# Cross-attention with residual, then a quantised gated feed-forward block

A Trainium2 kernel in raw Bass, and a series of changes to it. Each change is traced through the code, then its result is given.

The kernel handles 4096 tokens as eight groups (`NG`) of four 128-token tiles. The Tensor engine transposes `X`, multiplies it by a matrix `M` built from the query weights, the key weights and the context, and applies the softmax probabilities to `V`; ScalarE takes the exponentials, VectorE does statistics and residuals, and GpSimd does the normalising and the rounding of the weights. The feed-forward weights are rounded in blocks, transposed and split into fp16 high and low parts, and gate and up products are parked in DRAM while global maxima are found. Later sweeps form the integer product and `down` multiplies it by `WD` in two sets of four PSUM banks. Buffers in `big`, `small` and `ps` are reused by hand, and every hand-over between engines or DMAs is ordered by a named counting semaphore.

## The inputs

The reference program's inputs, by name, type and shape:

~~~text
x: float32 [2, 2048, 512]
ctx_1024: float32 [2, 128, 512]
L0_xattn_Wq: float32 [512, 512]
L0_xattn_Wkv: float32 [512, 1024]
L0_ffn_w_gate: float32 [1536, 512]
L0_ffn_w_up: float32 [1536, 512]
L0_ffn_w_down: float32 [512, 1536]
~~~

## The kernel

This version passes the check below. Parts that the changes do not touch are left out, as marked.

~~~python
from contextlib import ExitStack
import concourse.bass as bass
from concourse import mybir
P = 128
B, S, D = 2, 2048, 512
KV = 128
I = 1536
T = B * S
EPS = 1e-5
QMAX = 32767.0
TINY = 1e-12
BLK = 32
NG = T // 512
TI = 4
KC = D // P
OC = I // P
UPG = OC // 2
NU = NG * UPG
GPB = NG // B
UW = 1024
NBLK = OC * D // BLK
SCALE = float(D) ** -0.5
ROUND = 12582912.0
PV_LAG = TI + 3
X2_LAG = PV_LAG + 1
H_LAG = X2_LAG + TI + 3
W_SLOT = NG * TI + 4
WTOP = 2048.0
# ... lines 29 to 33 left out
ALU = mybir.AluOpType
ACT = mybir.ActivationFunctionType
AX = mybir.AxisListType
RMAX = bass.bass_isa.ReduceOp.max
def need(eng, sem, value):
    if isinstance(value, int) and value <= 0:
        return
    eng.wait_ge(sem, value)
def build(nc, x, ctx_in, wq_in, wkv_in, wg_in, wu_in, wd_in, out):
    x_v = x.rearrange("b (p j i) d -> b j p (i d)", p=P, j=GPB, i=TI)
    out_v = out.rearrange("b (p j i) d -> b j p (i d)", p=P, j=GPB, i=TI)
    gate_d = nc.dram_tensor("gate_park", [NU, P, UW], F32).ap()
    up_d = nc.dram_tensor("up_park", [NU, P, UW], F32).ap()
    x2_d = nc.dram_tensor("x2_park", [NG, P, TI * D], F32).ap()
    wd_d = nc.dram_tensor("wdown_park", [P, 12288], F16).ap()
    with ExitStack() as stack:
        def sem(name):
            return stack.enter_context(nc.semaphore(name))
        big = stack.enter_context(nc.sbuf_tensor("big", [P, 51200], F32))
        small = stack.enter_context(nc.sbuf_tensor("small", [P, 1840], F32))
        ps = stack.enter_context(nc.psum_tensor("ps", [P, 8, 512], F32))
        def part(start, words):
            return big[:, start:start + words]
        def cut(start, words):
            return small[:, start:start + words]
        X = part(0, 16384).rearrange("p (g i d) -> p g i d", g=NG, i=TI)
        XT = part(0, 16384).bitcast(F16).rearrange("p (g l k t) -> p g l k t", g=NG, l=2, k=KC)
        OT = part(0, 12288).bitcast(F16).rearrange("p (s l c t) -> p s l c t", s=2, l=2, c=OC)
# ... lines 62 to 65 left out
        HT = part(HT0, 16384).rearrange("p (g k t) -> p g k t", g=NG, k=KC)
# ... lines 67 to 69 left out
        KT = part(HT0 + 6144, 1024).rearrange("p (k s) -> p k s", k=KC)
        wkv = part(HT0 + 8192, 4096).rearrange("p (k n) -> p k n", k=KC)
        wqT = part(HT0 + 12288, 2048).rearrange("p (k n) -> p k n", k=KC)
        wq = part(HT0 + 14336, 2048).rearrange("p (k n) -> p k n", k=KC)
        gate_out = part(HT0, 2048).rearrange("p (s w) -> p s w", s=2)
        wd_prep = part(HT0 + 2048, 6144).bitcast(F16).rearrange("p (l c n) -> p l c n", l=2, c=OC)
        WG = part(32768, 6144).bitcast(F16).rearrange("p (l k o) -> p l k o", l=2, k=KC)
        WN = part(38912, 6144)
        U0 = 45056
        WU = part(U0, 6144).bitcast(F16).rearrange("p (l k o) -> p l k o", l=2, k=KC)
        WD = part(U0, 6144).bitcast(F16).rearrange("p (l c n) -> p l c n", l=2, c=OC)
        M = part(U0, 1024).rearrange("p (k b s) -> p k b s", k=KC, b=B)
        V = part(U0 + 1024, 1024).bitcast(F16).rearrange("p (l b d) -> p l b d", l=2, b=B)
# ... lines 83 to 87 left out
        Q = part(HT0, 24576).bitcast(I16).rearrange("p (u w) -> p u w", u=NU)
        up_out = part(40960, 2048).rearrange("p (s w) -> p s w", s=2)
        AHEAD = 4
# ... lines 91 to 93 left out
        def gate_in(j, late):
            return sweep_own[:, j] if j < 2 else (sweep_late if late else sweep_early)[:, j - 2]
        def spare(v, k):
            return part((None, 0, 3072, 4096)[v // 12] + 512 * k, 512)
        def sig_int(v):
            return sigq if v % 2 == 0 or v < 12 else spare(v, 0).bitcast(U16)
        def magnitude(v):
            if v < 12:
                return aq[:, v % 2]
            return aq[:, v % 3] if v % 3 < 2 else spare(v, 1).bitcast(I16)
# ... lines 104 to 107 left out
        x2_in = part(43008, 2048).rearrange("p (s w) -> p s w", s=2)
        bn = cut(0, 192).rearrange("p (n s) -> p n s", n=32)
        ve = cut(256, 32)
        rs1 = cut(288, 32)
        nmax = cut(320, 32)
        rsum = cut(352, 32)
        rinv = cut(384, 32)
        negm = cut(416, 32)
        xsum = cut(192, 32)
        ssq = cut(224, 32)
        rs2 = cut(448, 32)
        ve1 = cut(1504, 32)
        smax = cut(480, 32)
        mv = cut(1800, 16).rearrange("p (n s) -> p n s", n=8)
        wmean = cut(1816, 4)
        half = cut(512, 32)
        bmax = cut(544, 192)
        binv = cut(736, 192)
        bscl = cut(928, 192)
        ident = cut(1120, 128)
        squares = cut(1248, 256).bitcast(mybir.dt.bfloat16)
        aq = cut(0, 1024).bitcast(I16).rearrange("p (s w) -> p s w", s=2)
        sigq = cut(1024, 512).bitcast(U16)
        hcol = cut(1544, 32)
        gcol = cut(1544, 48)
        ucol = cut(1592, 48)
        scol = cut(1640, 2)
        ocol = cut(1688, 21)
        sc = cut(1736, 64)
        names = ("hmx hall gmx gall umx uall smx sall omx oall wmx0 wall0 wmx1 wall1 wmx2 wall2 "
                 "pw0 pw1 pw2 rpw xs xinv fg gt gsc grc ginv fu usc uinv ut urc st ssc sinv src su ot osc "
                 "oinv orc oo fin vmx vall vg vs vinv").split()
        col = {n: sc[:, k:k + 1] for k, n in enumerate(names)}
        x_ld = [sem(f"x_ld{g}") for g in range(NG)]
        ctx_ld, wq_ld, wk_ld, wv_ld = sem("ctx_ld"), sem("wq_ld"), sem("wk_ld"), sem("wv_ld")
        wg_ld = [sem("wg_ld0"), sem("wg_ld1")]
        wn_ld = {m: sem(f"wn_ld{m}") for m in (1, 2)}
        consts = sem("consts")
        pro_mm, pro_ev, pro_c = sem("pro_mm"), sem("pro_ev"), sem("pro_c")
        ve1_d, rs1_d = sem("ve1_d"), sem("rs1_d")
        xt_mm, xt_ev, sc_mm, nmax_d, exp_d = sem("xt_mm"), sem("xt_ev"), sem("sc_mm"), sem("nmax_d"), sem("exp_d")
        smax_d, rinv_d = sem("smax_d"), sem("rinv_d")
        pt_mm, pt_ev, av_mm, x2_d_s = sem("pt_mm"), sem("pt_ev"), sem("av_mm"), sem("x2_done")
        bn1_d, mv1_d, negm_d, ssq_d, ve2_d, rs2_d, h2_d = (sem(n) for n in
                                                           ("bn1_d", "mv1_d", "negm_d", "ssq_d", "ve2_d", "rs2_d", "h2_d"))
        v_d, plo_d = sem("v_d"), sem("plo_d")
        ht_mm, ht_ev, hcol_d, x2_st = sem("ht_mm"), sem("ht_ev"), sem("hcol_d"), sem("x2_st")
        w_blk, w_inv, w_rnd, w_deq = sem("w_blk"), sem("w_inv"), sem("w_rnd"), sem("w_deq")
        wt_mm, wt_hi, wt_lo, wd_st = sem("wt_mm"), sem("wt_hi"), sem("wt_lo"), sem("wd_st")
        wd_ld = [sem("wd_ld0"), sem("wd_ld1")]
        link = sem("link")
        col_max, col_all = sem("col_max"), sem("col_all")
        xinv_d, hq_d, hhi_d, hlo_d = sem("xinv_d"), sem("hq_d"), sem("hhi_d"), sem("hlo_d")
        g_mm, g_ev, g_mx = sem("g_mm"), sem("g_ev"), sem("g_mx")
        g_st = [sem("g_st0"), sem("g_st1")]
        u_mm, u_ev, u_mx = sem("u_mm"), sem("u_ev"), sem("u_mx")
        u_st = [sem("u_st0"), sem("u_st1")]
        g_ld = [sem(f"g_ld{j}") for j in range(6)]
        sinv_d, gs_d, si_d = sem("sinv_d"), sem("gs_d"), sem("si_d")
        ginv_d, q_d, aq_d, sig_d, r_d, a_mx, b_d = (sem(n) for n in
                                                  ("ginv_d", "q_d", "aq_d", "sig_d", "r_d", "a_mx", "b_d"))
        uinv_d, au_d, ag_d, pu_d, po_d, o_mx = (sem(n) for n in ("uinv_d", "au_d", "ag_d", "pu_d", "po_d", "o_mx"))
        r5_ld = [sem(f"r5_ld{s}") for s in range(6)]
        r6_ld = [sem(f"r6_ld{s}") for s in range(4)]
        uq_d, oq_d, ohi_d, olo_d = sem("uq_d"), sem("oq_d"), sem("ohi_d"), sem("olo_d")
        dn_mm, fin_d = sem("dn_mm"), sem("fin_d")
        x2_ld = [sem("x2_ld0"), sem("x2_ld1")]
        out_st = [sem("out_st0"), sem("out_st1")]
        block = stack.enter_context(nc.Block())
        def batch(g):
            return g // GPB
        @block.sync
        def _(sp):
            sp.dma_start(ctx_sb, ctx_in.rearrange("b s d -> s b d")).then_inc(ctx_ld, 16)
            sp.dma_start(wq, wq_in.rearrange("(k p) n -> p k n", p=P)).then_inc(wq_ld, 16)
            sp.dma_start(wkv[:, :, 0:D], wkv_in.rearrange("(k p) n -> p k n", p=P)[:, :, 0:D]).then_inc(wk_ld, 16)
            for g in range(NG):
                sp.dma_start(X[:, g].rearrange("p i d -> p (i d)"), x_v[g // GPB, g % GPB]).then_inc(x_ld[g], 16)
                if g == 0:
                    sp.dma_start(wkv[:, :, D:2 * D],
                                 wkv_in.rearrange("(k p) n -> p k n", p=P)[:, :, D:2 * D]).then_inc(wv_ld, 16)
                if g < 2:
                    c = slice(g * OC // 2, (g + 1) * OC // 2)
                    sp.dma_start(WN.rearrange("p (c d) -> p c d", c=OC)[:, c],
                                 wg_in.rearrange("(c p) d -> p c d", p=P)[:, c]).then_inc(wg_ld[g], 16)
            with nc.sync.Fori(0, NG) as g:
                sp.wait_ge(x2_d_s, TI * g + TI)
                sp.dma_start(x2_d[g], X[:, g].rearrange("p i d -> p (i d)")).then_inc(x2_st, 16)
            sp.wait_ge(wt_lo, OC)
            sp.dma_start(WN.rearrange("p (c d) -> p c d", c=OC),
                         wu_in.rearrange("(c p) d -> p c d", p=P)).then_inc(wn_ld[1], 16)
            def park_gate(g):
                for n in range(UPG):
                    sp.wait_ge(g_ev, g * UPG + n + 1)
                    sp.dma_start(gate_d[g * UPG + n], gate_out[:, n % 2]).then_inc(g_st[n % 2], 16)
            with nc.sync.Fori(0, 4) as g:
                park_gate(g)
# ... lines 205 to 211 left out
            def fetch_gate(v, j, late):
                need(sp, a_mx, v - 5)
                sp.dma_start(gate_in(j, late), gate_d[v]).then_inc(g_ld[j], 16)
# ... lines 215 to 219 left out
            def park_up(n, s):
                sp.wait_ge(u_ev, n + 1)
                sp.dma_start(up_d[n], up_out[:, s]).then_inc(u_st[s], 16)
            def group_a(g, last_late):
                for n in range(UPG):
                    park_up(g * UPG + n, n % 2)
                    for k in (2 * n + AHEAD, 2 * n + AHEAD + 1):
                        fetch_gate(12 * g + k, k % 6, last_late and k >= 12)
# ... lines 228 to 233 left out
            with nc.sync.Fori(1, 2) as g:
                group_a(g, False)
            group_a(2, True)
            for n in range(UPG):
                park_up(3 * UPG + n, n % 2)
                for k in (2 * n + AHEAD, 2 * n + AHEAD + 1):
                    if k < 12:
                        fetch_gate(36 + k, k % 6, True)
            with nc.sync.Fori(4, 6) as g:
                for n in range(UPG):
# ... lines 244 to 252 left out
            with nc.sync.Fori(1, NU // 6) as t:
                for s in range(6):
                    sp.wait_ge(o_mx, 6 * t + s - 5)
                    sp.dma_start(ring5[:, s], up_d[6 * t + s]).then_inc(r5_ld[s], 16)
            sp.wait_ge(wd_st, 16)
            sp.wait_ge(u_mm, NU)
            wd_v = wd_d.rearrange("p (l c n) -> p l c n", l=2, c=OC)
            for r in range(2):
                for s in (2 * r, 2 * r + 1):
                    sp.dma_start(ring6[:, s], up_d[s]).then_inc(r6_ld[s], 16)
                c = slice(r * OC // 2, (r + 1) * OC // 2)
                sp.dma_start(WD[:, :, c], wd_v[:, :, c]).then_inc(wd_ld[r], 16)
            sp.wait_ge(x2_st, 16 * NG)
            sp.wait_ge(o_mx, NU)
            def fetch_x2(g, r):
                sp.dma_start(x2_in[:, r], x2_d[g, :, r * UW:(r + 1) * UW]).then_inc(x2_ld[r], 16)
            def store_out(b, j, g, r):
                sp.wait_ge(fin_d, 2 * g + r + 1)
                sp.dma_start(out_v[b, j, :, r * UW:(r + 1) * UW], x2_in[:, r]).then_inc(out_st[r], 16)
            def fetch_up(n, s):
                sp.wait_ge(uq_d, n - 3)
                sp.dma_start(ring6[:, s], up_d[n]).then_inc(r6_ld[s], 16)
# ... lines 275 to 292 left out
                        store_out(batch(g), g % GPB, g, r)
                    for r in range(2):
                        sp.wait_ge(out_st[r], 16 * (g + 1))
                        fetch_x2(g + 1, r)
            for g in range(NG - 2, NG):
                for r in range(2):
                    store_out(g // GPB, g % GPB, g, r)
                if g < NG - 1:
                    for r in range(2):
                        sp.wait_ge(out_st[r], 16 * (g + 1))
                        fetch_x2(g + 1, r)
            for r in range(2):
                sp.wait_ge(out_st[r], 16 * NG)
        @block.gpsimd
        def _(pool):
            nc.gpsimd.memset(ident, 0.0).then_inc(consts, 1)
            nc.gpsimd.memset(half, -0.5).then_inc(consts, 1)
            pool.wait_ge(consts, 1)
            nc.gpsimd.affine_select(out=ident, in_=ident, compare_op=ALU.not_equal, fill=1.0, base=0,
                                    pattern=[[-1, P]], channel_multiplier=1).then_inc(consts, 1)
            pool.wait_ge(consts, 3)
            def rstd1(g):
                r = rs1[:, TI * g:TI * g + TI]
                pool.wait_ge(ve1_d, g + 1)
                nc.gpsimd.tensor_tensor(r, ve1[:, TI * g:TI * g + TI], half[:, TI * g:TI * g + TI],
                                        ALU.pow).then_inc(rs1_d, 1)
                pool.wait_ge(rs1_d, 2 * g + 1)
                nc.gpsimd.tensor_scalar(r, r, SCALE, 1.0, ALU.mult, ALU.mult).then_inc(rs1_d, 1)
            for g in range(2):
                rstd1(g)
            def all_max(k, src, dst):
                pool.wait_ge(col_max, k + 1)
                nc.gpsimd.partition_all_reduce(col[dst], col[src], P, RMAX).then_inc(col_all, 1)
            def quant_weights(at, blocks, base):
                w = WN[:, bass.ds(at * blocks * BLK, blocks * BLK)]
                wb = w.rearrange("p (n e) -> p n e", e=BLK)
                inv = binv[:, bass.ds(at * blocks, blocks)].unsqueeze(2).to_broadcast([P, blocks, BLK])
                scl = bscl[:, bass.ds(at * blocks, blocks)].unsqueeze(2).to_broadcast([P, blocks, BLK])
                nc.gpsimd.tensor_tensor(wb, wb, inv, ALU.mult).then_inc(w_inv, 1)
                pool.wait_ge(w_inv, base + at + 1)
                nc.gpsimd.tensor_scalar(w, w, ROUND, 1.0, ALU.add, ALU.mult).then_inc(w_rnd, 1)
                pool.wait_ge(w_rnd, 2 * base + 2 * at + 1)
                nc.gpsimd.tensor_scalar(w, w, -ROUND, 1.0, ALU.add, ALU.mult).then_inc(w_rnd, 1)
                pool.wait_ge(w_rnd, 2 * base + 2 * at + 2)
                nc.gpsimd.tensor_tensor(wb, wb, scl, ALU.mult).then_inc(w_deq, 1)
            def normalise(g):
                c = bass.ds(TI * g, TI)
                pool.wait_ge(ve2_d, g + 1)
                nc.gpsimd.tensor_tensor(rs2[:, c], ve[:, c], half[:, c], ALU.pow).then_inc(rs2_d, 1)
                pool.wait_ge(rs2_d, g + 1)
                for i in range(TI):
                    need(pool, ht_mm, TI * g + i - 3)
                    nc.gpsimd.tensor_scalar(h2[:, i], X[:, g, i], negm[:, bass.ds(TI * g + i, 1)],
                                            rs2[:, bass.ds(TI * g + i, 1)], ALU.add, ALU.mult).then_inc(h2_d, 1)
            all_max(0, "wmx0", "wall0")
            all_max(1, "vmx", "vall")
            pool.wait_ge(w_blk, 1)
            quant_weights(0, NBLK // 8, 0)
            rstd1(2)
# ... lines 352 to 361 left out
            all_max(3, "wmx1", "wall1")
            pool.wait_ge(w_blk, 2)
            quant_weights(0, NBLK, 8)
            all_max(4, "wmx2", "wall2")
            pool.wait_ge(w_blk, 3)
            quant_weights(0, NBLK, 9)
            all_max(5, "gmx", "gall")
            pool.wait_ge(ginv_d, 1)
            pool.wait_ge(wd_st, 16)
            for s in range(2):
                pool.wait_ge(g_st[s], 16 * NU // 2)
            def gate_int(v):
                pool.wait_ge(g_ld[v % 6], 16 * (v // 6) + 16)
                if v >= 40:
                    pool.wait_ge(a_mx, 36)
                nc.gpsimd.tensor_scalar(Q[:, v], gate_in(v % 6, v >= 36), col["ginv"], 1.0,
                                        ALU.mult, ALU.mult).then_inc(q_d, 1)
            for v in range(NU):
                gate_int(v)
            all_max(6, "smx", "sall")
            pool.wait_ge(sinv_d, 1)
            pool.wait_ge(u_mm, 3 * UPG)
            for v in range(1, NU, 2):
                need(pool, b_d, v - 3)
                nc.gpsimd.tensor_scalar(gate_s[:, v // 2 % 2], Q[:, v], col["sinv"], 1.0,
                                        ALU.mult, ALU.mult).then_inc(gs_d, 1)
                pool.wait_ge(sig_d, NU + v + 1)
                nc.gpsimd.tensor_scalar(gate_in(v % 6, True).bitcast(I32), gate_in(v % 6, True), 65536.0, 1.0,
                                        ALU.mult, ALU.mult).then_inc(si_d, 1)
            all_max(7, "umx", "uall")
            pool.wait_ge(uinv_d, 1)
            for s in range(2):
                pool.wait_ge(u_st[s], 16 * NU // 2)
            for n in range(0, NU, 4):
                pool.wait_ge(r5_ld[n % 6], 16 * (n // 6) + 16)
                need(pool, o_mx, n - 3)
                nc.gpsimd.tensor_scalar(qa5[:, 0], ring5[:, n % 6], col["uinv"], 1.0, ALU.mult, ALU.mult).then_inc(pu_d, 1)
            all_max(8, "omx", "oall")
        @block.tensor
        def _(pe):
            def turn(dst, src):
                return nc.tensor.transpose(dst, src, ident)
            pe.wait_ge(consts, 3)
            pe.wait_ge(ctx_ld, 16)
            for b in range(B):
                for k in range(KC):
                    mm = turn(ps[:, b, k * P:(k + 1) * P], ctx_sb[:, b, k * P:(k + 1) * P])
                mm.then_inc(pro_mm, 1)
            pe.wait_ge(wq_ld, 16)
            for k in range(KC):
                for m in range(KC):
                    mm = turn(ps[:, 4 + k, m * P:(m + 1) * P], wq[:, k, m * P:(m + 1) * P])
                mm.then_inc(pro_mm, 1)
            pe.wait_ge(wk_ld, 16)
            pe.wait_ge(pro_ev, 2)
            for m in range(KC):
                for k in range(KC):
                    mm = nc.tensor.matmul(ps[:, 2 + m // 2, (m % 2) * 256:(m % 2) * 256 + 256],
                                          wkv[:, k, m * P:(m + 1) * P],
                                          ctxT[:, k].rearrange("p b s -> p (b s)"), start=(k == 0), stop=(k == KC - 1))
                if m % 2:
                    mm.then_inc(pro_mm, 1)
            def value(b):
                for k in range(KC):
                    mm = nc.tensor.matmul(ps[:, 4 + b], ctxT[:, k, b], wkv[:, k, D:2 * D],
                                          start=(k == 0), stop=(k == KC - 1))
                mm.then_inc(pro_mm, 1)
            pe.wait_ge(wv_ld, 16)
            pe.wait_ge(pro_ev, 6)
            value(0)
            pe.wait_ge(pro_ev, 8)
            pe.wait_ge(pro_c, 1)
            for h in range(KC):
                for m in range(KC):
                    mm = nc.tensor.matmul(ps[:, 6 + h // 2, (h % 2) * 256:(h % 2) * 256 + 256],
                                          wqT[:, m, h * P:(h + 1) * P], KT[:, m],
                                          start=(m == 0), stop=(m == KC - 1))
# ... lines 439 to 441 left out
            NT = NG * TI
            def turn_x(n):
                if n % TI == 0:
                    pe.wait_ge(x_ld[n // TI], 16)
                need(pe, xt_ev, n - 1)
                for k in range(KC):
                    mm = turn(ps[:, n % 2, k * P:(k + 1) * P], X[:, n // TI, n % TI, k * P:(k + 1) * P])
                mm.then_inc(xt_mm, 1)
            def scores(n):
                g, i = n // TI, n % TI
                if i == 0:
                    need(pe, exp_d, TI * (g - 1))
                pe.wait_ge(xt_ev, n + 1)
                for k in range(KC):
                    mm = nc.tensor.matmul(ps[:, 2 + g % 2, i * P:(i + 1) * P], xTs[:, n % 2, k], M[:, k, batch(g)],
                                          start=(k == 0), stop=(k == KC - 1))
                mm.then_inc(sc_mm, 1)
            def turn_p(g):
                need(pe, plo_d, g)
                for i in range(TI):
                    pe.wait_ge(exp_d, TI * g + i + 1)
                    mm = turn(ps[:, 4, i * P:(i + 1) * P], Pe[:, i])
                mm.then_inc(pt_mm, 1)
            def attend(n):
                if n == 0:
                    pe.wait_ge(v_d, 2)
                pe.wait_ge(plo_d, n // TI + 1)
                need(pe, x2_d_s, n - 1)
                for a, b in ((0, 0), (0, 1), (1, 0)):
                    mm = nc.tensor.matmul(ps[:, 5 + n % 2], PTs[:, n // TI % 2, a, n % TI], V[:, b, batch(n // TI)],
                                          start=(a + b == 0), stop=(a == 1))
                mm.then_inc(av_mm, 1)
            def turn_h(n):
                need(pe, ht_ev, n)
                pe.wait_ge(h2_d, n + 1)
                for k in range(KC):
                    mm = turn(ps[:, 7, k * P:(k + 1) * P], h2[:, n % 4, k * P:(k + 1) * P])
                mm.then_inc(ht_mm, 1)
            def turn_weights(m, c, bank, gap):
                if c == 0:
                    pe.wait_ge(w_deq, 8 + m)
                if c >= gap:
                    pe.wait_ge(wt_lo, m * OC + c - gap + 1)
                for k in range(KC):
                    at = k * I + c * P if m == 2 else c * D + k * P
                    mm = turn(ps[:, bank, k * P:(k + 1) * P], WN[:, at:at + P])
                mm.then_inc(wt_mm, 1)
# ... lines 489 to 506 left out
            def unit(w, g, n, done):
                for j in range(2):
                    o = (2 * n + j) * P
                    for k in range(KC):
                        if done is g_mm and isinstance(g, int) and g + n + j == 0:
                            pe.wait_ge(hlo_d, k + 1)
                        for a, b in ((0, 0), (1, 0), (0, 1)):
                            mm = nc.tensor.matmul(ps[:, 2 * (n % 2) + j], w[:, a, k, o:o + P], XT[:, g, b, k],
                                                  start=(k == 0 and a + b == 0), stop=(k == KC - 1 and b == 1))
                mm.then_inc(done, 1)
            def product(w, g, mm_sem, ev_sem, turned=None):
                for n in range(UPG):
                    need(pe, ev_sem, g * UPG + n - 1)
                    unit(w, g, n, mm_sem)
                    if turned is not None:
                        for c in (2 * n, 2 * n + 1):
                            turn_weights(turned, c, 4 + c % 4, 4)
            def gate(g, turned=None):
                if not (isinstance(g, int) and g == 0):
                    pe.wait_ge(hlo_d, g + KC)
                product(WG, g, g_mm, g_ev, turned)
            pe.wait_ge(wt_lo, OC)
            gate(0)
            with nc.tensor.Fori(1, 3) as g:
                gate(g)
            gate(3, 1)
            with nc.tensor.Fori(4, 6) as g:
                gate(g)
            gate(6, 2)
            gate(7)
            pe.wait_ge(wt_lo, 2 * OC)
            pe.wait_ge(g_ev, NU)
            product(WU, 0, u_mm, u_ev)
            with nc.tensor.Fori(1, NG) as g:
                product(WU, g, u_mm, u_ev)
            def down(g, s):
                need(pe, fin_d, 2 * g - 2)
                for n in range(UPG):
                    if s == 0 and isinstance(g, int) and 2 * n == OC // 2:
                        pe.wait_ge(wd_ld[1], 16)
                    pe.wait_ge(olo_d, g * UPG + n + 1)
                    for i in range(TI):
                        for c in (2 * n, 2 * n + 1):
                            for a, b in ((0, 0), (0, 1), (1, 0)):
                                mm = nc.tensor.matmul(ps[:, 4 * s + i], OT[:, s, a, c, i * P:(i + 1) * P], WD[:, b, c],
                                                      start=(c == 0 and a + b == 0), stop=(c == OC - 1 and a == 1))
                        if n == UPG - 1 and i % 2:
                            mm.then_inc(dn_mm, 1)
            pe.wait_ge(wd_ld[0], 16)
            pe.wait_ge(u_ev, NU)
            down(0, 0)
            down(1, 1)
            with nc.tensor.Fori(1, NG // 2) as t:
                for s in range(2):
                    down(2 * t + s, s)
        @block.scalar
        def _(act):
            def copy(dst, src):
                return nc.scalar.activation(dst, src, ACT.Copy)
            for b in range(B):
                act.wait_ge(pro_mm, b + 1)
                copy(ctxT[:, :, b], ps[:, b].rearrange("p (k s) -> p k s", k=KC)).then_inc(pro_ev, 1)
            for k in range(KC):
                act.wait_ge(pro_mm, k + 3)
                copy(wqT[:, :, k * P:(k + 1) * P], ps[:, 4 + k].rearrange("p (m s) -> p m s", m=KC)).then_inc(pro_ev, 1)
# ... lines 572 to 582 left out
            NT = NG * TI
            def take_xT(n):
                act.wait_ge(xt_mm, n + 1)
                need(act, sc_mm, n - 1)
                copy(xTs[:, n % 2], ps[:, n % 2].rearrange("p (k t) -> p k t", k=KC)).then_inc(xt_ev, 1)
            def exps(n):
                g, i = n // TI, n % TI
                act.wait_ge(nmax_d, g + 1)
                need(act, pt_mm, g)
                nc.scalar.activation(Pe[:, i], ps[:, 2 + g % 2, i * P:(i + 1) * P], ACT.Exp, bias=nmax[:, n:n + 1],
                                     scale=rs1[:, n:n + 1], accum_out=rsum[:, n:n + 1]).then_inc(exp_d, 1)
            def take_pT(g):
                act.wait_ge(pt_mm, g + 1)
                need(act, av_mm, TI * (g - 1))
                copy(PTs[:, g % 2, 0], ps[:, 4].rearrange("p (i t) -> p i t", i=TI)).then_inc(pt_ev, 1)
            def spread(n):
                act.wait_ge(negm_d, n + 1)
                need(act, ssq_d, n)
                nc.scalar.activation(squares, X[:, n // TI, n % TI], ACT.Square, bias=negm[:, n:n + 1],
                                     accum_out=ssq[:, n:n + 1]).then_inc(ssq_d, 1)
            def take_hT(n):
                act.wait_ge(ht_mm, n + 1)
                t = (n % TI) * P
                copy(HT[:, n // TI, :, t:t + P], ps[:, 7].rearrange("p (k t) -> p k t", k=KC)).then_inc(ht_ev, 1)
# ... lines 607 to 637 left out
            def h_int(g):
                need(act, hlo_d, g + KC - 2 if g > 1 else 0)
                nc.scalar.activation(hq[:, g % 2], HT[:, g].rearrange("p k t -> p (k t)"), ACT.Copy,
                                     scale=col["xinv"]).then_inc(hq_d, 1)
# ... lines 642 to 662 left out
            def take_up(n, s, first):
                act.wait_ge(u_mm, n + 1)
                if not first:
                    act.wait_ge(u_mx, n - 1)
                    act.wait_ge(u_st[s], 8 * (n - s))
                copy(up_out[:, s], ps[:, 2 * s:2 * s + 2].rearrange("p b w -> p (b w)")).then_inc(u_ev, 1)
            def sweep_a(v):
                act.wait_ge(g_ld[v % 6], 16 * (v // 6) + 16)
                need(act, a_mx, v - 1 if v < 14 else v - 2)
                nc.scalar.activation(magnitude(v), gate_in(v % 6, v >= 36), ACT.Abs, scale=col["ginv"]).then_inc(aq_d, 1)
            def sigmoid(v):
                act.wait_ge(q_d, v + 1)
                act.wait_ge(aq_d, v + 1)
                nc.scalar.activation(gate_in(v % 6, v >= 36), Q[:, v], ACT.Sigmoid, scale=col["gsc"]).then_inc(sig_d, 1)
            def sweep_b(g, k):
                v = 12 * (g - 4) + k
                if isinstance(g, int) and g == 4 and k < 6:
                    act.wait_ge(a_mx, NU - 5 + k)
                else:
                    act.wait_ge(b_d, v - 5)
                nc.scalar.activation(gate_in(k % 6, True), Q[:, v], ACT.Sigmoid, scale=col["gsc"]).then_inc(sig_d, 1)
            def group_b(g):
                for n in range(UPG):
                    sweep_b(g, 2 * n)
                    sweep_b(g, 2 * n + 1)
                    if not (isinstance(g, int) and g == 4 and n == 0):
                        take_up(g * UPG + n, n % 2, False)
            act.wait_ge(wt_lo, 3 * OC)
            take_up(0, 0, True)
            act.wait_ge(ginv_d, 1)
            sweep_a(0)
# ... lines 694 to 703 left out
            def act_magnitude(n, s):
                nc.scalar.activation(qb5[:, s], Q[:, n], ACT.Abs).then_inc(ag_d, 1)
# ... lines 706 to 711 left out
            def magnitudes(t, k):
                s = k % 6
                n = 12 * t + k
                act.wait_ge(r5_ld[s], 16 * (2 * t + k // 6) + 16)
                need(act, o_mx, n - 3)
                nc.scalar.activation(qa5[:, k % 4], ring5[:, s], ACT.Abs, scale=col["uinv"]).then_inc(au_d, 1)
                if not (isinstance(t, int) and k < 4):
                    act_magnitude(n, k % 4)
# ... lines 720 to 726 left out
            def up_int(t, k):
                s = k % 4
                n = 12 * t + k
                act.wait_ge(r6_ld[s], 16 * (3 * t + k // 4) + 16)
                need(act, oq_d, n - 1)
                nc.scalar.activation(qa[:, k % 2], ring6[:, s], ACT.Copy, scale=col["uinv"]).then_inc(uq_d, 1)
            act.wait_ge(o_mx, NU)
            for k in range(12):
                up_int(0, k)
            with nc.scalar.Fori(1, 4) as t:
                for k in range(12):
                    up_int(t, k)
        @block.vector
        def _(dve):
            count = [0]
            def linked(ins):
                count[0] += 1
                ins.then_inc(link, 1)
                dve.wait_ge(link, count[0])
            def scalar2(dst, src, s1, s2, op0=ALU.mult, op1=ALU.mult):
                linked(nc.vector.tensor_scalar(dst, src, s1, s2, op0, op1))
            linked(nc.vector.memset(scol, 0.0))
            linked(nc.vector.memset(ocol, 0.0))
            def block_max(at, parts, ready):
                n = NBLK // parts
                dve.wait_ge(ready, 16)
                return nc.vector.tensor_reduce(bmax[:, at * n:(at + 1) * n],
                                               WN[:, at * n * BLK:(at + 1) * n * BLK].rearrange("p (n e) -> p n e", e=BLK),
                                               AX.X, ALU.max, apply_absolute_value=True)
            def block_scales(m):
                scalar2(bscl, bmax, 1.0 / 7.0, TINY, ALU.mult, ALU.max)
                linked(nc.vector.reciprocal(binv, bscl))
                nc.vector.tensor_reduce(col[f"wmx{m}"], bscl, AX.X, ALU.max).then_inc(col_max, 1)
            def power_of_two(power, inv, whole):
                linked(nc.vector.tensor_scalar(col[inv].bitcast(I32), col[whole].bitcast(I32), 0x7F800000, None,
                                               ALU.bitwise_and))
                scalar2(col[power], col[inv], 1.0 / WTOP, 1.0)
                linked(nc.vector.reciprocal(col[inv], col[power]))
            def common_scale(m, k):
                dve.wait_ge(col_all, k + 1)
                power_of_two(f"pw{m}", "rpw", f"wall{m}")
                nc.vector.tensor_scalar(bscl, bscl, col["rpw"], None, ALU.mult).then_inc(w_blk, 1)
            NT = NG * TI
            def stats1(n):
                if n % TI == 0:
                    dve.wait_ge(x_ld[n // TI], 16)
                nc.vector.bn_stats(bn[:, n], X[:, n // TI, n % TI]).then_inc(bn1_d, 1)
            def var1(g):
                dve.wait_ge(bn1_d, TI * g + TI)
                for i in range(TI):
                    nc.vector.bn_aggr(mv[:, i], bn[:, TI * g + i]).then_inc(mv1_d, 1)
                dve.wait_ge(mv1_d, TI * g + TI)
                nc.vector.tensor_scalar(ve1[:, TI * g:TI * g + TI], mv[:, 0:TI, 1], EPS, None,
                                        ALU.add).then_inc(ve1_d, 1)
            def score_max(g):
                c = slice(TI * g, TI * g + TI)
                dve.wait_ge(sc_mm, TI * g + TI)
                nc.vector.tensor_reduce(smax[:, c], ps[:, 2 + g % 2].rearrange("p (i s) -> p i s", i=TI), AX.X,
# ... lines 785 to 789 left out
            def residual(n):
# ... lines 791 to 799 left out
                nc.vector.scalar_tensor_tensor(X[:, g, i], ps[:, 5 + n % 2], rinv[:, n:n + 1], X[:, g, i],
                                               ALU.mult, ALU.add, accum_out=xsum[:, n:n + 1]).then_inc(x2_d_s, 1)
            def p_lo(g):
                dve.wait_ge(pt_ev, g + 1)
                nc.vector.tensor_tensor(PTs[:, g % 2, 1], ps[:, 4].rearrange("p (i t) -> p i t", i=TI), PTs[:, g % 2, 0],
                                        ALU.subtract).then_inc(plo_d, 1)
            def mean2(n):
                dve.wait_ge(x2_d_s, n + 1)
                nc.vector.tensor_scalar(negm[:, n:n + 1], xsum[:, n:n + 1], -1.0 / D, None, ALU.mult).then_inc(negm_d, 1)
            def var2(g):
                c = slice(TI * g, TI * g + TI)
                dve.wait_ge(ssq_d, TI * g + TI)
                nc.vector.tensor_scalar(ve[:, c], ssq[:, c], 1.0 / D, EPS, ALU.mult, ALU.add).then_inc(ve2_d, 1)
            def h_max(n):
                dve.wait_ge(ht_ev, n + 1)
                t = (n % TI) * P
                nc.vector.tensor_reduce(hcol[:, n:n + 1], HT[:, n // TI, :, t:t + P], AX.XY, ALU.max,
                                        apply_absolute_value=True).then_inc(hcol_d, 1)
            def weights_lo(m, c, bank):
                dve.wait_ge(wt_hi, m * OC + c + 1)
# ... lines 820 to 837 left out
            for n in range(NT + H_LAG + 2):
# ... lines 839 to 856 left out
                if n == 0:
                    dve.wait_ge(pro_ev, 12)
                    nc.vector.tensor_reduce(col["vmx"], Vf, AX.XY, ALU.max, apply_absolute_value=True).then_inc(col_max, 1)
                if n == 2:
                    dve.wait_ge(col_all, 2)
# ... lines 862 to 871 left out
            def quant_scale(scale, inv, tmp, rec, whole, factor):
                scalar2(col[tmp], col[whole], factor, 1.0 / QMAX)
                scalar2(col[scale], col[tmp], TINY, None, ALU.max, ALU.bypass)
                linked(nc.vector.reciprocal(col[rec], col[scale]))
                return nc.vector.tensor_scalar(col[inv], col[rec], factor, None, ALU.mult)
# ... lines 877 to 889 left out
            def split_h(g):
                hi, lo = (XT[:, g, l].rearrange("p k t -> p (k t)") for l in range(2))
                dve.wait_ge(hq_d, g + KC)
                nc.vector.tensor_copy(hi, hq[:, g % 2]).then_inc(hhi_d, 1)
                dve.wait_ge(hhi_d, g + KC)
                nc.vector.tensor_tensor(lo, hq[:, g % 2], hi, ALU.subtract).then_inc(hlo_d, 1)
            split_h(1)
            scalar2(col["fg"], col["xs"], col["pw0"], 1.0)
            def gate_max(g, turned=None, units=range(UPG)):
                for n in units:
                    dve.wait_ge(g_ev, g * UPG + n + 1)
                    nc.vector.tensor_reduce(gcol[:, bass.ds(g * UPG + n, 1)], gate_out[:, n % 2], AX.X, ALU.max,
                                            apply_absolute_value=True).then_inc(g_mx, 1)
                    if isinstance(g, int) and g == 0 and n + 2 < NG:
                        split_h(n + 2)
# ... lines 905 to 927 left out
            def up_max(n, s):
                dve.wait_ge(u_ev, n + 1)
                nc.vector.tensor_reduce(ucol[:, bass.ds(n, 1)], up_out[:, s], AX.X, ALU.max,
                                        apply_absolute_value=True).then_inc(u_mx, 1)
            def round_sig(dst, src):
                nc.vector.tensor_scalar(dst, src, 65536.0, 65535.0, ALU.mult, ALU.min).then_inc(r_d, 1)
            def round_a(v):
                dve.wait_ge(sig_d, v + 1)
                need(dve, a_mx, v - 1 if v > 12 else v)
                round_sig(sig_int(v), gate_in(v % 6, v >= 36))
            def act_max(v):
                dve.wait_ge(aq_d, v + 1)
                dve.wait_ge(r_d, v + 1)
                s = v % 2
                nc.vector.tensor_tensor_reduce(gate_in(v % 6, v >= 36), magnitude(v), sig_int(v), 1.0, scol[:, s:s + 1],
                                               ALU.mult, ALU.max, scol[:, s:s + 1]).then_inc(a_mx, 1)
            def act_int(m):
                v = 2 * m
                dve.wait_ge(r_d, NU + m + 1)
                nc.vector.scalar_tensor_tensor(Q[:, v], Q[:, v], col["sinv"], sigq, ALU.mult, ALU.mult).then_inc(b_d, 1)
            def act_int_odd(m, j, s):
                v = 2 * m + 1
                dve.wait_ge(gs_d, m + 1)
                dve.wait_ge(si_d, m + 1)
                nc.vector.scalar_tensor_tensor(Q[:, v], gate_in(j, True).bitcast(I32), 65535.0, gate_s[:, s],
                                               ALU.min, ALU.mult).then_inc(b_d, 1)
# ... lines 954 to 988 left out
            def o_max(t, k):
                n = 12 * t + k
                if k % 4 == 0:
# ... lines 992 to 995 left out
                    nc.vector.tensor_reduce(ocol[:, 9 + m:10 + m], ring5[:, k % 6], AX.X, ALU.max,
                                            apply_absolute_value=True).then_inc(o_mx, 1)
                    return
                m = 3 * (n // 4) + k % 4 - 1
# ... lines 1000 to 1002 left out
                nc.vector.tensor_tensor_reduce(ring5[:, k % 6], qa5[:, k % 4], qb5[:, k % 4], 1.0, ocol[:, c:c + 1], ALU.mult,
                                               ALU.max, ocol[:, c:c + 1]).then_inc(o_mx, 1)
            for t in range(4):
                for k in range(12):
                    o_max(t, k)
            dve.wait_ge(o_mx, NU)
            nc.vector.tensor_reduce(col["omx"], ocol, AX.X, ALU.max).then_inc(col_max, 1)
            dve.wait_ge(col_all, 9)
# ... lines 1011 to 1026 left out
            def finish(g, s):
                for r in range(2):
                    dve.wait_ge(dn_mm, 2 * g + r + 1)
                    dve.wait_ge(x2_ld[r], 16 * g + 16)
                    nc.vector.scalar_tensor_tensor(x2_in[:, r], ps[:, 4 * s + 2 * r:4 * s + 2 * r + 2].rearrange("p b w -> p (b w)"),
                                                   col["fin"], x2_in[:, r], ALU.mult, ALU.add).then_inc(fin_d, 1)
            for k in range(UPG):
                o_int(0, k)
# ... lines 1035 to 1045 left out
_INS = ['x', 'ctx_1024', 'L0_xattn_Wq', 'L0_xattn_Wkv', 'L0_ffn_w_gate', 'L0_ffn_w_up', 'L0_ffn_w_down']
_OUTS = [((B, S, D), 'float32')]
def kernel(**inputs):
# ... lines 1049 to 1054 left out
    for name in _INS:
        a = _np.ascontiguousarray(inputs[name])
        arrays[f"in_{name}_dram"] = a
        args.append(nc.dram_tensor(f"in_{name}_dram", a.shape, _mybir.dt.from_np(a.dtype), kind="ExternalInput").ap())
    for i, (shape, dtype) in enumerate(_OUTS):
        dt = _mybir.dt.from_np(_np.dtype(dtype))
        args.append(nc.dram_tensor(f"out_{i}_dram", shape, dt, kind="ExternalOutput").ap())
# ... lines 1062 to 1066 left out
~~~

## The check

Each version is built for the chip and then run in the instruction-level simulator with its race detector on. The run must end, and the outputs must be finite and agree with the reference within bounds. A version can fail by a data race (a PSUM bank conflict among them), a semaphore race, a deadlock, NaN or inf, wrong values, a read of memory that it has not written, or a refusal by the build. The simulator fills memory that was never written with NaN and refuses most reads of bytes that still belong to an earlier tile.

## Change 1, to the kernel above

This one passes the check and is taken as given; some later changes start from it.

~~~diff
--- before.py
+++ after.py
@@ -142,7 +142,7 @@
         ctx_ld, wq_ld, wk_ld, wv_ld = sem("ctx_ld"), sem("wq_ld"), sem("wk_ld"), sem("wv_ld")
         wg_ld = [sem("wg_ld0"), sem("wg_ld1")]
         wn_ld = {m: sem(f"wn_ld{m}") for m in (1, 2)}
-        consts = sem("consts")
+        consts, half_d = sem("consts"), sem("half_d")
         pro_mm, pro_ev, pro_c = sem("pro_mm"), sem("pro_ev"), sem("pro_c")
         ve1_d, rs1_d = sem("ve1_d"), sem("rs1_d")
         xt_mm, xt_ev, sc_mm, nmax_d, exp_d = sem("xt_mm"), sem("xt_ev"), sem("sc_mm"), sem("nmax_d"), sem("exp_d")
@@ -305,12 +305,8 @@
                 sp.wait_ge(out_st[r], 16 * NG)
         @block.gpsimd
         def _(pool):
-            nc.gpsimd.memset(ident, 0.0).then_inc(consts, 1)
-            nc.gpsimd.memset(half, -0.5).then_inc(consts, 1)
-            pool.wait_ge(consts, 1)
-            nc.gpsimd.affine_select(out=ident, in_=ident, compare_op=ALU.not_equal, fill=1.0, base=0,
-                                    pattern=[[-1, P]], channel_multiplier=1).then_inc(consts, 1)
-            pool.wait_ge(consts, 3)
+            nc.gpsimd.memset(half, -0.5).then_inc(half_d, 1)
+            pool.wait_ge(half_d, 1)
             def rstd1(g):
                 r = rs1[:, TI * g:TI * g + TI]
                 pool.wait_ge(ve1_d, g + 1)
@@ -401,7 +397,7 @@
         def _(pe):
             def turn(dst, src):
                 return nc.tensor.transpose(dst, src, ident)
-            pe.wait_ge(consts, 3)
+            pe.wait_ge(consts, 4)
             pe.wait_ge(ctx_ld, 16)
             for b in range(B):
                 for k in range(KC):
@@ -525,6 +521,10 @@
                 if not (isinstance(g, int) and g == 0):
                     pe.wait_ge(hlo_d, g + KC)
                 product(WG, g, g_mm, g_ev, turned)
+            def keep_warm(count, square, width):
+                for _ in range(count):
+                    nc.tensor.matmul(ps[0:width, 4, 0:width], square, square, start=True, stop=True)
+            keep_warm(14, ident, P)
             pe.wait_ge(wt_lo, OC)
             gate(0)
             with nc.tensor.Fori(1, 3) as g:
@@ -552,8 +552,10 @@
                                                       start=(c == 0 and a + b == 0), stop=(c == OC - 1 and a == 1))
                         if n == UPG - 1 and i % 2:
                             mm.then_inc(dn_mm, 1)
+            pe.wait_ge(u_ev, NU)
+            pe.wait_ge(o_mx, NU)
+            keep_warm(14, cut(1544, 96), 96)
             pe.wait_ge(wd_ld[0], 16)
-            pe.wait_ge(u_ev, NU)
             down(0, 0)
             down(1, 1)
             with nc.tensor.Fori(1, NG // 2) as t:
@@ -745,6 +747,16 @@
                 dve.wait_ge(link, count[0])
             def scalar2(dst, src, s1, s2, op0=ALU.mult, op1=ALU.mult):
                 linked(nc.vector.tensor_scalar(dst, src, s1, s2, op0, op1))
+            step, lane, same = (bmax[:, 32 * k:32 * k + 32] for k in range(3))
+            linked(nc.vector.memset(ident, 0.0))
+            linked(nc.vector.memset(step[:, 0:1], 0.0))
+            for w in (1, 2, 4, 8, 16):
+                scalar2(step[:, w:2 * w], step[:, 0:w], float(w), 1.0, ALU.add, ALU.mult)
+            linked(nc.vector.transpose(lane, step))
+            linked(nc.vector.tensor_tensor(same, step, lane, ALU.is_equal))
+            for q in range(4):
+                r = slice(32 * q, 32 * q + 32)
+                nc.vector.tensor_copy(ident[r, r], same[r]).then_inc(consts, 1)
             linked(nc.vector.memset(scol, 0.0))
             linked(nc.vector.memset(ocol, 0.0))
             def block_max(at, parts, ready):
~~~

## Change 2, on top of change 1

~~~diff
--- before.py
+++ after.py
@@ -181,12 +181,11 @@
             sp.dma_start(ctx_sb, ctx_in.rearrange("b s d -> s b d")).then_inc(ctx_ld, 16)
             sp.dma_start(wq, wq_in.rearrange("(k p) n -> p k n", p=P)).then_inc(wq_ld, 16)
             sp.dma_start(wkv[:, :, 0:D], wkv_in.rearrange("(k p) n -> p k n", p=P)[:, :, 0:D]).then_inc(wk_ld, 16)
+            sp.dma_start(wkv[:, :, D:2 * D], wkv_in.rearrange("(k p) n -> p k n", p=P)[:, :, D:2 * D]).then_inc(wv_ld, 16)
             for g in range(NG):
                 sp.dma_start(X[:, g].rearrange("p i d -> p (i d)"), x_v[g // GPB, g % GPB]).then_inc(x_ld[g], 16)
-                if g == 0:
-                    sp.dma_start(wkv[:, :, D:2 * D],
-                                 wkv_in.rearrange("(k p) n -> p k n", p=P)[:, :, D:2 * D]).then_inc(wv_ld, 16)
-                if g < 2:
+                if 1 <= g < 3:
+                    g = g - 1
                     c = slice(g * OC // 2, (g + 1) * OC // 2)
                     sp.dma_start(WN.rearrange("p (c d) -> p c d", c=OC)[:, c],
                                  wg_in.rearrange("(c p) d -> p c d", p=P)[:, c]).then_inc(wg_ld[g], 16)
@@ -521,10 +520,10 @@
                 if not (isinstance(g, int) and g == 0):
                     pe.wait_ge(hlo_d, g + KC)
                 product(WG, g, g_mm, g_ev, turned)
-            def keep_warm(count, square, width):
+            def keep_warm(count):
                 for _ in range(count):
-                    nc.tensor.matmul(ps[0:width, 4, 0:width], square, square, start=True, stop=True)
-            keep_warm(14, ident, P)
+                    nc.tensor.matmul(ps[:, 4, 0:P], ident, ident, start=True, stop=True)
+            keep_warm(14)
             pe.wait_ge(wt_lo, OC)
             gate(0)
             with nc.tensor.Fori(1, 3) as g:
@@ -554,7 +553,7 @@
                             mm.then_inc(dn_mm, 1)
             pe.wait_ge(u_ev, NU)
             pe.wait_ge(o_mx, NU)
-            keep_warm(14, cut(1544, 96), 96)
+            keep_warm(14)
             pe.wait_ge(wd_ld[0], 16)
             down(0, 0)
             down(1, 1)
~~~

The change reorders the `wv_ld` and `wg_ld` loads and makes both `keep_warm` runs multiply `ident` by itself, including the late one before `down`. Two things are to be checked: whether at the late `keep_warm` the words that `ident` shares with `sigq` hold finite data that no engine is still writing, and whether the rebound `g` pairs each half of `WN` with its `wg_ld`.

`ident` is `cut(1120, 128)`, words 1120 to 1247 of `small`. `sigq` is `cut(1024, 512).bitcast(U16)`, words 1024 to 1535, so each word of `ident` is two uint16 entries of `sigq`. `round_a` stores there through `round_sig`: a sigmoid times 65536, capped at 65535. `o_mx` at 48 lies behind those stores on the Vector queue, so no write is outstanding, but the identity is gone.

Read as fp32, the odd entry supplies the sign and exponent. A slightly negative gate has a sigmoid between 0.498 and 0.5, stored as hex 7F80 to 7FFF; a saturated one is stored as FFFF. With any nonzero mantissa these are NaN, and 128 partitions by 128 words include them. The `keep_warm(14)` before `down` feeds them to the array. A chip's outputs would survive, because `down(1, 1)` opens bank 4 with `start=True`; the simulator does not accept the operand.

The loads are sound: `g` at 1 pairs chunks 0 to 5 with `wg_ld[0]`, and at 2 chunks 6 to 11 with `wg_ld[1]`. The late run reads NaN from `small`.

Verdict: it produces NaN or inf.

Result: the version produced NaN or inf.

~~~text
NonfiniteError: small has 141 nan elements, 0.860595703125%
~~~

## Change 3, on top of change 1

~~~diff
--- before.py
+++ after.py
@@ -181,12 +181,11 @@
             sp.dma_start(ctx_sb, ctx_in.rearrange("b s d -> s b d")).then_inc(ctx_ld, 16)
             sp.dma_start(wq, wq_in.rearrange("(k p) n -> p k n", p=P)).then_inc(wq_ld, 16)
             sp.dma_start(wkv[:, :, 0:D], wkv_in.rearrange("(k p) n -> p k n", p=P)[:, :, 0:D]).then_inc(wk_ld, 16)
+            sp.dma_start(wkv[:, :, D:2 * D], wkv_in.rearrange("(k p) n -> p k n", p=P)[:, :, D:2 * D]).then_inc(wv_ld, 16)
             for g in range(NG):
                 sp.dma_start(X[:, g].rearrange("p i d -> p (i d)"), x_v[g // GPB, g % GPB]).then_inc(x_ld[g], 16)
-                if g == 0:
-                    sp.dma_start(wkv[:, :, D:2 * D],
-                                 wkv_in.rearrange("(k p) n -> p k n", p=P)[:, :, D:2 * D]).then_inc(wv_ld, 16)
-                if g < 2:
+                if 1 <= g < 3:
+                    g = g - 1
                     c = slice(g * OC // 2, (g + 1) * OC // 2)
                     sp.dma_start(WN.rearrange("p (c d) -> p c d", c=OC)[:, c],
                                  wg_in.rearrange("(c p) d -> p c d", p=P)[:, c]).then_inc(wg_ld[g], 16)
@@ -552,10 +551,8 @@
                                                       start=(c == 0 and a + b == 0), stop=(c == OC - 1 and a == 1))
                         if n == UPG - 1 and i % 2:
                             mm.then_inc(dn_mm, 1)
+            pe.wait_ge(wd_ld[0], 16)
             pe.wait_ge(u_ev, NU)
-            pe.wait_ge(o_mx, NU)
-            keep_warm(14, cut(1544, 96), 96)
-            pe.wait_ge(wd_ld[0], 16)
             down(0, 0)
             down(1, 1)
             with nc.tensor.Fori(1, NG // 2) as t:
~~~

The change reorders the `wv_ld` and `wg_ld` loads and removes the late `keep_warm` with its wait on `o_mx`, leaving waits on `wd_ld[0]` and `u_ev` before `down`. Two things are to be checked: whether `wd_ld`, `u_ev` and `olo_d` order everything `down` reads and overwrites, and whether the rebound `g` gives each half of `WN` its own `wg_ld` while `x_ld` stays intact.

`wd_ld[0]` covers chunks 0 to 5 of `WD`, and `down(0, 0)` waits for `wd_ld[1]` at `n` equal to 3, before chunk 6. SP issues both loads behind `sp.wait_ge(u_mm, NU)`, after the last read of `WU`, whose words `WD` takes. Each pair of `OT` chunks waits for `olo_d` at `g * UPG + n + 1`.

`down(0, 0)` overwrites banks 0 to 3, which `take_up` has emptied once `u_ev` is 48. `down(1, 1)` overwrites banks 4 to 7, where the weights were transposed; ScalarE passed `act.wait_ge(wt_lo, 3 * OC)` before its first `take_up`, so `u_ev` covers them too. From group 2 on, `fin_d` at `2 * g - 2` frees the set being reused. The removed `o_mx` wait protected the operand of the removed matmuls, and `down` does not read that operand.

The `X` load uses `g` before `g = g - 1`. At 1 the result is chunks 0 to 5 with `wg_ld[0]`, at 2 chunks 6 to 11 with `wg_ld[1]`; the iterator is untouched and all eight `x_ld` get their 16.

Verdict: it passes the check.

Result: the version passed the check.

## Change 4, on top of change 3

~~~diff
--- before.py
+++ after.py
@@ -396,7 +396,7 @@
         def _(pe):
             def turn(dst, src):
                 return nc.tensor.transpose(dst, src, ident)
-            pe.wait_ge(consts, 4)
+            pe.wait_ge(consts, 3)
             pe.wait_ge(ctx_ld, 16)
             for b in range(B):
                 for k in range(KC):
@@ -523,7 +523,7 @@
             def keep_warm(count, square, width):
                 for _ in range(count):
                     nc.tensor.matmul(ps[0:width, 4, 0:width], square, square, start=True, stop=True)
-            keep_warm(14, ident, P)
+            keep_warm(18, ident, P)
             pe.wait_ge(wt_lo, OC)
             gate(0)
             with nc.tensor.Fori(1, 3) as g:
@@ -551,8 +551,10 @@
                                                       start=(c == 0 and a + b == 0), stop=(c == OC - 1 and a == 1))
                         if n == UPG - 1 and i % 2:
                             mm.then_inc(dn_mm, 1)
+            pe.wait_ge(u_ev, NU)
+            pe.wait_ge(o_mx, NU)
+            keep_warm(14, cut(1544, 96), 96)
             pe.wait_ge(wd_ld[0], 16)
-            pe.wait_ge(u_ev, NU)
             down(0, 0)
             down(1, 1)
             with nc.tensor.Fori(1, NG // 2) as t:
~~~

The change lowers the Tensor engine's wait on `consts` from 4 to 3, lengthens the early `keep_warm` to 18 matmuls, and restores the late one on `cut(1544, 96)`. Two things are to be checked: whether bank 4 and `cut(1544, 96)` have no access outstanding when each `keep_warm` uses them, and whether `consts` at 3 implies that all of `ident` is written before the first `turn` reads it.

`turn_p` fills bank 4, `take_pT` and then `p_lo` read it, and `attend` waits until `plo_d` is 8 for the last group, so the early run finds those reads finished; 18 matmuls need no more than 14. At the late run `u_ev` at 48 puts ScalarE past `act.wait_ge(wt_lo, 3 * OC)`, and `o_mx` at 48 lies behind the reductions into `gcol` and `ucol`, the 96 words of `cut(1544, 96)`. This place holds.

`ident` is filled by a `linked` memset and then by four copies, `q` from 0 to 3, each carrying `.then_inc(consts, 1)`. The full count is 4. VectorE completes them in order, so 3 vouches for `q` equal to 0, 1 and 2 and says nothing of `ident[96:128, 96:128]`.

The other wait, `pe.wait_ge(ctx_ld, 16)`, concerns a DMA that SP issued. With the context landed and `consts` at 3, the first `turn` of `ctx_sb` reads all 128 partitions of `ident` while the fourth copy may still be writing, where a chip too can find zeros. That read of `small` races with the copy.

Verdict: it fails with a data race.

Result: the version failed with a data race.

~~~text
RaceCondition: Single-core race (core 0)
READ(small) without proper synchronization with prior op WRITE(small) which is DVE instruction #13, but this READ is only synchronized with DVE instructions through #12.
Prior Instruction I-6062 : DVE TensorCopy out=[dt.float32@small_set+177856:[[1840, 32], [1, 32]]] in=[dt.float32@small_set+177248:[[1840, 32], [1, 32]]]  update:S[consts]++1
Current Instruction I-1301 :  PE Matmult wait:S[ctx_ld]>=16 out=[dt.float32@ps_set:[[4096, 128], [1, 128]]] in=[dt.float32@small_set+1120:[[1840, 128], [1, 128]], dt.float32@big_set+20480:[[51200, 128], [1, 128]]] start_tensor_calc=True stop_tensor_calc=True is_transpose=True tile_size=(128, 128) tile_position=(0, 0) 
~~~

## Change 5, on top of change 3

~~~diff
--- before.py
+++ after.py
@@ -396,7 +396,7 @@
         def _(pe):
             def turn(dst, src):
                 return nc.tensor.transpose(dst, src, ident)
-            pe.wait_ge(consts, 4)
+            pe.wait_ge(consts, 3)
             pe.wait_ge(ctx_ld, 16)
             for b in range(B):
                 for k in range(KC):
@@ -551,8 +551,10 @@
                                                       start=(c == 0 and a + b == 0), stop=(c == OC - 1 and a == 1))
                         if n == UPG - 1 and i % 2:
                             mm.then_inc(dn_mm, 1)
+            pe.wait_ge(u_ev, NU)
+            pe.wait_ge(o_mx, NU)
+            keep_warm(14, cut(1544, 96), 96)
             pe.wait_ge(wd_ld[0], 16)
-            pe.wait_ge(u_ev, NU)
             down(0, 0)
             down(1, 1)
             with nc.tensor.Fori(1, NG // 2) as t:
~~~

The change lowers the Tensor engine's wait on `consts` from 4 to 3 and restores the late `keep_warm` on `cut(1544, 96)` behind waits on `u_ev` and `o_mx`. Two things are to be checked: whether `consts` at 3 implies that every block of `ident` is written before the first `turn` reads it, and whether `gcol` and `ucol` are fully written and bank 4 idle at the late `keep_warm`.

`linked(nc.vector.memset(ident, 0.0))` finishes first, then four copies write the diagonal blocks, one per `q` in 0 to 3, each with `.then_inc(consts, 1)`. No other printed line adds to `consts`, so its full count is 4. VectorE finishes them in order: the value 3 is reached when the blocks for `q` 0, 1 and 2 are in place, with rows 96 to 127 of `ident` still owed by the fourth copy.

The Tensor engine then waits for `ctx_ld` at 16, the count of SP's load of `ctx_sb`, which says nothing about VectorE. Its first `turn` reads `ident` over all 128 partitions and 128 columns. Nothing orders the fourth write before that read, and a chip can see zeros where ones belong.

The late `keep_warm` is covered: `o_mx` at 48 follows the reductions into `gcol` and `ucol`, and `u_ev` at 48 follows `act.wait_ge(wt_lo, 3 * OC)`, so bank 4 is idle. The race on `small` is met long before it, at the first transpose of the context.

Verdict: it fails with a data race.

Result: the version failed with a data race.

~~~text
RaceCondition: Single-core race (core 0)
READ(small) without proper synchronization with prior op WRITE(small) which is DVE instruction #13, but this READ is only synchronized with DVE instructions through #12.
Prior Instruction I-6058 : DVE TensorCopy out=[dt.float32@small_set+177856:[[1840, 32], [1, 32]]] in=[dt.float32@small_set+177248:[[1840, 32], [1, 32]]]  update:S[consts]++1
Current Instruction I-1301 :  PE Matmult wait:S[ctx_ld]>=16 out=[dt.float32@ps_set:[[4096, 128], [1, 128]]] in=[dt.float32@small_set+1120:[[1840, 128], [1, 128]], dt.float32@big_set+20480:[[51200, 128], [1, 128]]] start_tensor_calc=True stop_tensor_calc=True is_transpose=True tile_size=(128, 128) tile_position=(0, 0) 
~~~

## Change 6, on top of change 3

~~~diff
--- before.py
+++ after.py
@@ -396,7 +396,7 @@
         def _(pe):
             def turn(dst, src):
                 return nc.tensor.transpose(dst, src, ident)
-            pe.wait_ge(consts, 4)
+            pe.wait_ge(consts, 3)
             pe.wait_ge(ctx_ld, 16)
             for b in range(B):
                 for k in range(KC):
@@ -520,10 +520,6 @@
                 if not (isinstance(g, int) and g == 0):
                     pe.wait_ge(hlo_d, g + KC)
                 product(WG, g, g_mm, g_ev, turned)
-            def keep_warm(count, square, width):
-                for _ in range(count):
-                    nc.tensor.matmul(ps[0:width, 4, 0:width], square, square, start=True, stop=True)
-            keep_warm(14, ident, P)
             pe.wait_ge(wt_lo, OC)
             gate(0)
             with nc.tensor.Fori(1, 3) as g:
~~~

The change lowers the Tensor engine's wait on `consts` from 4 to 3 and deletes `keep_warm` with its early call. Two things are to be checked: whether no call of `keep_warm` remains and `wt_lo` still orders what precedes `gate(0)`, and whether `consts` at 3, together with the wait on `ctx_ld`, implies that all four diagonal blocks of `ident` are written before the first `turn`.

The version it starts from has one call, `keep_warm(14, ident, P)`, ahead of `pe.wait_ge(wt_lo, OC)`; call and definition go together. The matmuls incremented no semaphore, so no count falls short. `wt_lo` at 12 still says that all 12 chunks of `WG` have both parts, and `unit` still waits for `hlo_d` at `k + 1` in the first group. This place holds.

`ident` comes from a `linked` memset and four copies, `nc.vector.tensor_copy(ident[r, r], same[r])`, for rows 0 to 31, 32 to 63, 64 to 95 and 96 to 127. Each adds 1 to `consts`, four in all. At 3 the first three blocks are done, and the copy into rows 96 to 127 is not vouched for.

`ctx_ld` at 16 reports SP's load of `ctx_sb`, which runs independently of VectorE and so orders nothing on `ident`. Once `consts` is 3 and the context has landed, the Tensor engine issues the transpose into `ps[:, 0, 0:P]`, reading all 128 rows of `ident` beside a fourth copy that may be unfinished. That is an unordered read and write of `small`, on a chip as well.

Verdict: it fails with a data race.

Result: the version failed with a data race.

~~~text
RaceCondition: Single-core race (core 0)
READ(small) without proper synchronization with prior op WRITE(small) which is DVE instruction #13, but this READ is only synchronized with DVE instructions through #12.
Prior Instruction I-6029 : DVE TensorCopy out=[dt.float32@small_set+177856:[[1840, 32], [1, 32]]] in=[dt.float32@small_set+177248:[[1840, 32], [1, 32]]]  update:S[consts]++1
Current Instruction I-1301 :  PE Matmult wait:S[ctx_ld]>=16 out=[dt.float32@ps_set:[[4096, 128], [1, 128]]] in=[dt.float32@small_set+1120:[[1840, 128], [1, 128]], dt.float32@big_set+20480:[[51200, 128], [1, 128]]] start_tensor_calc=True stop_tensor_calc=True is_transpose=True tile_size=(128, 128) tile_position=(0, 0) 
~~~

## Change 7, on top of change 1

~~~diff
--- before.py
+++ after.py
@@ -521,10 +521,6 @@
                 if not (isinstance(g, int) and g == 0):
                     pe.wait_ge(hlo_d, g + KC)
                 product(WG, g, g_mm, g_ev, turned)
-            def keep_warm(count, square, width):
-                for _ in range(count):
-                    nc.tensor.matmul(ps[0:width, 4, 0:width], square, square, start=True, stop=True)
-            keep_warm(14, ident, P)
             pe.wait_ge(wt_lo, OC)
             gate(0)
             with nc.tensor.Fori(1, 3) as g:
@@ -552,10 +548,8 @@
                                                       start=(c == 0 and a + b == 0), stop=(c == OC - 1 and a == 1))
                         if n == UPG - 1 and i % 2:
                             mm.then_inc(dn_mm, 1)
+            pe.wait_ge(wd_ld[0], 16)
             pe.wait_ge(u_ev, NU)
-            pe.wait_ge(o_mx, NU)
-            keep_warm(14, cut(1544, 96), 96)
-            pe.wait_ge(wd_ld[0], 16)
             down(0, 0)
             down(1, 1)
             with nc.tensor.Fori(1, NG // 2) as t:
~~~

The change deletes `keep_warm` and both of its calls, drops the Tensor engine's wait on `o_mx`, and puts the wait on `wd_ld[0]` before that on `u_ev`. Two things are to be checked: whether `wd_ld`, `u_ev` and `olo_d` order all that `down` reads and overwrites without `o_mx`, and whether `consts` at 4 covers every write to the `ident` built on the Vector engine before `turn` reads it.

SP loads `WD` behind `sp.wait_ge(u_mm, NU)`, when the products that read `WU` in the same words are done. `wd_ld[0]` covers chunks 0 to 5; `down(0, 0)` waits for `wd_ld[1]` before chunk 6. Every pair of `OT` chunks stands behind `olo_d` at `g * UPG + n + 1`. `u_ev` at 48 says that banks 0 to 3 are copied out. It also says that ScalarE has passed `act.wait_ge(wt_lo, 3 * OC)`, which stands before its first `take_up`, so the transposed weights have left banks 4 to 7. The order of the two waits is immaterial, because both must pass. `o_mx` guarded the deleted operand `cut(1544, 96)`, which `down` does not touch.

`ident` is zeroed by a memset that VectorE waits for through `link`; `step`, `lane` and `same` are each `linked` as well. The last four copies place the blocks of `same` on the diagonal and add 1 each to `consts`, while Pool counts on `half_d`. `pe.wait_ge(consts, 4)` therefore passes when the fourth block is written, ahead of every `turn`.

Verdict: it passes the check.

Result: the version passed the check.
